# A change to a kernel

A Trainium2 kernel in raw Bass for eight cores. Each change is traced through the code before it is run; then its result is given, and at the end why.

## The inputs

From the reference program:

~~~python
kernel_name = 'mk_seq_preln_d1_jaxref_1024_0ae864'
def setup_inputs(seed: int = 0):
    np.random.seed(seed)
    _w = jnp.asarray
    def _L0_attn_setup():
        import jax, jax.numpy as jnp
        import numpy as np
        D_MODEL = 1024
        SCALE = float(np.sqrt(D_MODEL))
        key = jax.random.key(seed)
        k1, k2, k3 = jax.random.split(key, 3)
        input_data = jax.random.normal(k1, (4, 2048, D_MODEL), dtype=jnp.float32)
        qk = jax.random.normal(k2, (D_MODEL, D_MODEL), dtype=jnp.float32) / SCALE
        ov = jax.random.normal(k3, (D_MODEL, D_MODEL), dtype=jnp.float32) / SCALE
        return {'input_data': input_data, 'qk': qk, 'ov': ov}
    _L0_attn_in = _L0_attn_setup()
    def _L0_ffn_setup():
        import jax, jax.numpy as jnp
        import numpy as np
        from jax import lax
        DIM = 1024
        N_EXPERTS = 16
        TOPK = 4
        N_GROUPS = 4
        TOPK_GROUPS = 2
        ROUTE_SCALE = 1.0
        INTER = 512
        SHARED_INTER = 2 * INTER
        def _gate(x, gate_w):
            T = x.shape[0]
            logits = x @ gate_w.T
            scores = jax.nn.softmax(logits.astype(jnp.float32), axis=-1)
            original_scores = scores
            g = scores.reshape(T, N_GROUPS, N_EXPERTS // N_GROUPS)
            group_scores = g.max(axis=-1)
            _, gidx = lax.top_k(group_scores, TOPK_GROUPS)
            gmask = jnp.zeros_like(group_scores).at[jnp.arange(T)[:, None], gidx].set(1.0)
            masked = (g * gmask[..., None]).reshape(T, N_EXPERTS)
            _, indices = lax.top_k(masked, TOPK)
            weights = jnp.take_along_axis(original_scores, indices, axis=1)
            weights = weights * ROUTE_SCALE
            return (weights.astype(x.dtype), indices)
        key = jax.random.key(seed)
        ks = jax.random.split(key, 8)
        s = lambda fan_in: 1.0 / np.sqrt(fan_in)
        return {'x': jax.random.normal(ks[0], (2, 1024, DIM), dtype=jnp.float32), 'gate_w': jax.random.normal(ks[1], (N_EXPERTS, DIM), dtype=jnp.float32) * s(DIM), 'w1': jax.random.normal(ks[2], (N_EXPERTS, DIM, INTER), dtype=jnp.float32) * s(DIM), 'w2': jax.random.normal(ks[3], (N_EXPERTS, INTER, DIM), dtype=jnp.float32) * s(INTER), 'w3': jax.random.normal(ks[4], (N_EXPERTS, DIM, INTER), dtype=jnp.float32) * s(DIM), 'ws1': jax.random.normal(ks[5], (DIM, SHARED_INTER), dtype=jnp.float32) * s(DIM), 'ws2': jax.random.normal(ks[6], (SHARED_INTER, DIM), dtype=jnp.float32) * s(SHARED_INTER), 'ws3': jax.random.normal(ks[7], (DIM, SHARED_INTER), dtype=jnp.float32) * s(DIM)}
    _L0_ffn_in = _L0_ffn_setup()
    _d = {
        "L0_attn_input_data": _L0_attn_in["input_data"],
        "L0_attn_qk": _L0_attn_in["qk"],
        "L0_attn_ov": _L0_attn_in["ov"],
        "L0_ffn_gate_w": _L0_ffn_in["gate_w"],
        "L0_ffn_w1": _L0_ffn_in["w1"],
        "L0_ffn_w2": _L0_ffn_in["w2"],
        "L0_ffn_w3": _L0_ffn_in["w3"],
        "L0_ffn_ws1": _L0_ffn_in["ws1"],
        "L0_ffn_ws2": _L0_ffn_in["ws2"],
        "L0_ffn_ws3": _L0_ffn_in["ws3"],
    }
    _x0 = _d["L0_attn_input_data"]
    _d["L0_attn_input_data"] = jax.random.normal(jax.random.fold_in(jax.random.key(seed), 1), (2, 8192, 1024), dtype=_x0.dtype)
    del _x0
    return _d
~~~

## The kernel

This version passes the check below. Parts that the changes do not touch are left out, as marked.

~~~python
import contextlib
import numpy as np
import concourse.bass as bass
import concourse.mybir as mybir
from concourse.bass_utils import run_bass_kernel_spmd
F32 = mybir.dt.float32
BF16 = mybir.dt.bfloat16
I32 = mybir.dt.int32
U32 = mybir.dt.uint32
AF = mybir.ActivationFunctionType
ALU = mybir.AluOpType
AX = mybir.AxisListType
D = 1024
SEQ = 8192
NSLOT = 16
NT = NSLOT * 128
NPANEL = 8
PKT = 8
NEXP = 16
NEX2 = NEXP + 2
# ... lines 21 to 27 left out
NTILE = (TOPK * NT + NEXP * 127) // 128
NROW = NTILE * 128
NW = NEXP * 128
WCOL = 12288
CVW = 2048
# ... lines 33 to 37 left out
TAB = {}
# ... lines 39 to 43 left out
JOBS = []
for _p in range(NPANEL):
    for _m in range(2 * _p, NSLOT):
        JOBS.append((_p, _m))
# ... lines 48 to 66 stand in the diff
                order.append(("ftp", m))
            elif d == 5:
                order.append(("fov", m))
    for p in range(NPANEL):
        j0, n = FIRST[p], FIRST[p + 1] - FIRST[p]
        steps = max(n - 2, 3)
# ... lines 73 to 84 stand in the diff
                    nu += 1
            after(j)
    j = len(JOBS)
    order += [("ll", j - 1), ("pt", j - 1), ("pv", j - 2)]
    after(j)
    order.append(("pv", j - 1))
    for d in range(1, 6):
        after(j + d)
    return order
ORDER = attention_order()
SUSERS = [(what, k) for what, k in ORDER if what in ("qk", "fov")]
SUIX = {use: i for i, use in enumerate(SUSERS)}
class Once:
# ... lines 98 to 100 left out
    def wait_ge(self, sem, value):
        if value > self.got.get(sem.name, 0):
            self.eng.wait_ge(sem, value)
            self.got[sem.name] = value
def _bcast(ap, inner):
    return bass.AP(ap.tensor, ap.offset, [list(ap.ap[0]), list(ap.ap[1]), [0, inner]])
def b3(a, inner):
    return a.rearrange("p (a b) -> p a b", b=inner)
def build_program():
    nc = bass.Bass("TRN2", target_bir_lowering=False)
    x_seq = nc.dram_tensor("x_seq", [SEQ, D], F32, kind="ExternalInput").ap()
    x_own = nc.dram_tensor("x_own", [NSLOT, 128, D], F32, kind="ExternalInput").ap()
    maskd = nc.dram_tensor("mask", [128, 512], F32, kind="ExternalInput").ap()
    identd = nc.dram_tensor("ident", [128, 128], F32, kind="ExternalInput").ap()
    qk_img = nc.dram_tensor("qk_img", [128, 8 * D], F32, kind="ExternalInput").ap()
    ov_img = nc.dram_tensor("ov_img", [128, 8 * D], F32, kind="ExternalInput").ap()
    gwt_img = nc.dram_tensor("gwt_img", [128, 128], F32, kind="ExternalInput").ap()
# ... lines 118 to 125 stand in the diff
        def sem(name):
            return stk.enter_context(nc.semaphore(name))
        def sb(name, shape, dt, on=stk):
            return on.enter_context(nc.sbuf_tensor(name, shape, dt))
        def ps(name, shape, dt, on):
            return on.enter_context(nc.psum_tensor(name, shape, dt))
# ... lines 132 to 135 left out
        ACC = sb("ACC", [128, NSLOT * D], F32)
        IDB = sb("IDB", [128, 128], BF16)
        attn = contextlib.ExitStack()
        STG = sb("STG", [128, 3 * D], F32, attn)
        XOWNF = sb("XOWNF", [128, D], F32, attn)
        XLNBF = sb("XLNBF", [128, 2 * D], BF16, attn)
        MASKBB = sb("MASKBB", [128, 512], BF16, attn)
        def acc(m):
            return ACC[:, m * D:(m + 1) * D]
        def smc(c, n=1):
# ... lines 146 to 153 stand in the diff
        C_RSTD, C_NMR = 64, 80
        def lncell(lane, k):
            return smc(32 + 8 * lane + k)
        Q = sb("Q", [128, 8 * NT], BF16, attn)
        OVB = sb("OVB", [128, 8 * D], BF16, attn)
        KP = [sb(f"KP{i}", [128, 8 * 1024], BF16, attn) for i in range(2)]
# ... lines 160 to 174 stand in the diff
        q_mm, q_evv, q_eva = sem("q_mm"), sem("q_evv"), sem("q_eva")
        qk_done, mx_done, nm_step, nm_done = sem("qk_done"), sem("mx_done"), sem("nm_step"), sem("nm_done")
        al_done, ex_done, ll_done = sem("al_done"), sem("ex_done"), sem("ll_done")
        pt_done, pt_ev, pv_done, ac_done = sem("pt_done"), sem("pt_ev"), sem("pv_done"), sem("ac_done")
        f_in, f_rl, f_norm, f_mm, f_add = sem("f_in"), sem("f_rl"), sem("f_norm"), sem("f_mm"), sem("f_add")
        f_bn, f_tp, f_tev = sem("f_bn"), sem("f_tp"), sem("f_tev")
        def qsl(dch, lo, n):
            return Q[:, dch * NT + lo: dch * NT + lo + n]
        def kslice(buf, dch, lo, n):
# ... lines 184 to 201 stand in the diff
        def nresc(j):
# ... lines 203 to 220 stand in the diff
                if what == "qk":
                    w.wait_ge(ex_done, n + 1)
                else:
# ... lines 224 to 258 stand in the diff
                elif what == "fnorm":
# ... lines 260 to 266 stand in the diff
            g.dma_start(dst, src).then_inc(cv_done, 16)
        def att_vector(v):
            w = Once(v)
            w.wait_ge(consts_set, 4)
            def unit(u):
                lane = u % 2
                w.wait_ge(x_ld[u % 3], 16 * (u // 3 + 1))
                w.wait_ge(u_norm, u - 1)
                w.wait_ge(u_stat, 4 * u)
                v.bn_stats(BST[:, 0:6], stg(u)[:, 0:512]).then_inc(u_stat, 1)
                v.bn_stats(BST[:, 6:12], stg(u)[:, 512:1024]).then_inc(u_stat, 1)
                w.wait_ge(u_stat, 4 * u + 2)
# ... lines 279 to 284 stand in the diff
                S = PS_S[SUIX[("qk", j)] % 2]
                w.wait_ge(qk_done, j + 1)
                w.wait_ge(nm_done, j - 1)
# ... lines 288 to 291 left out
                else:
# ... lines 293 to 298 left out
                    w.wait_ge(ex_done, FIRST[p])
                    v.tensor_add(smc(C_NM + m), smc(C_NM + m), smc(C_TMD + par)).then_inc(nm_done, 1)
            def ll(j):
                p, m = JOBS[j]
# ... lines 303 to 305 left out
                else:
                    w.wait_ge(al_done, nresc(j))
                    w.wait_ge(ll_done, FIRST[p])
                    v.scalar_tensor_tensor(smc(C_LL + m), smc(C_LL + m), smc(C_ALPHA + j % 3),
                                           smc(C_RSUM + j % 2), ALU.mult, ALU.add).then_inc(ll_done, 1)
            def pv(j):
# ... lines 312 to 318 stand in the diff
                    v.scalar_tensor_tensor(acc(m), acc(m), smc(C_ALPHA + j % 3), PS_PV[:, :],
                                           ALU.mult, ALU.add).then_inc(ac_done, 1)
            def fnorm(m):
# ... lines 322 to 324 left out
            def fov(m):
                S = PS_S[SUIX[("fov", m)] % 2]
# ... lines 327 to 331 left out
                w.wait_ge(u_stat, 4 * NUNIT if m >= 14 else 0)
                v.bn_stats(FST[:, 0:6], acc(m)[:, 0:512]).then_inc(f_bn, 1)
                v.bn_stats(FST[:, 6:12], acc(m)[:, 512:1024]).then_inc(f_bn, 1)
                w.wait_ge(f_bn, 3 * m + 2)
                v.bn_aggr(MV[:, 2 * m: 2 * m + 2], FST[:, :]).then_inc(f_bn, 1)
# ... lines 337 to 346 stand in the diff
                elif what == "ll":
                    ll(k)
                elif what == "pv":
                    pv(k)
                elif what == "fnorm":
                    fnorm(k)
                elif what == "fov":
                    fov(k)
        def att_scalar(s):
            w = Once(s)
            w.wait_ge(consts_set, 4)
            def unit(u):
                lane = u % 2
                w.wait_ge(u_stat, 4 * u + 4)
                s.activation(lncell(lane, LNV), lncell(lane, VAR), AF.Ln,
                             bias=CONST[:, 2:3]).then_inc(u_scale, 1)
                w.wait_ge(u_scale, 3 * u + 1)
                s.activation(lncell(lane, RSTD), lncell(lane, LNV), AF.Exp,
                             scale=CONST[:, 1:2]).then_inc(u_scale, 1)
                w.wait_ge(u_scale, 3 * u + 2)
# ... lines 367 to 380 stand in the diff
                p, m = JOBS[j]
                par, ext = j % 2, width(j)
                S = PS_S[SUIX[("qk", j)] % 2]
# ... lines 384 to 394 left out
            def pt(j):
                w.wait_ge(pt_done, j + 1)
                w.wait_ge(pv_done, j - 2)
                s.copy(PTS[:, (j % 3) * 1024: (j % 3) * 1024 + width(j)],
                       PSPT[:, 0:width(j)]).then_inc(pt_ev, 1)
            def fnorm(m):
# ... lines 401 to 403 left out
                s.activation(FB, acc(m), AF.Identity, scale=smc(C_RL + m % 2)).then_inc(f_norm, 1)
            def ftp(m):
                w.wait_ge(f_tp, m + 1)
                w.wait_ge(f_mm, m)
                s.copy(FT, PSTP[:, :]).then_inc(f_tev, 1)
            for what, k in ORDER:
                if what == "unit":
                    unit(k)
# ... lines 412 to 418 stand in the diff
                elif what == "pt":
                    pt(k)
                elif what == "fnorm":
                    fnorm(k)
                elif what == "ftp":
                    ftp(k)
# ... lines 425 to 441 stand in the diff
                p, m = JOBS[j]
                k = SUIX[("qk", j)]
# ... lines 444 to 453 stand in the diff
                             start=True, stop=False)
                for bank in range(width(j) // 512):
                    for dch in range(8):
                        ins = t.matmul(S[:, bank * 512:(bank + 1) * 512], qsl(dch, m * 128, 128),
                                       kslice(p % 2, dch, bank * 512, 512),
                                       start=(dch == 0 and bank != mask_bank), stop=(dch == 7))
                ins.then_inc(qk_done, 1)
# ... lines 461 to 466 stand in the diff
                ins.then_inc(pt_done, 1)
            def pv(j):
                p, m = JOBS[j]
# ... lines 470 to 475 stand in the diff
                        ins = t.matmul(PS_PV[:, half * 512:(half + 1) * 512], PTS[:, lo: lo + 128],
                                       vslice(p % 2, kt, half * 512, 512),
                                       start=(kt == 0), stop=(kt == nkt - 1))
                ins.then_inc(pv_done, 1)
# ... lines 480 to 485 stand in the diff
                ins.then_inc(f_tp, 1)
            def fov(m):
                k = SUIX[("fov", m)]
                w.wait_ge(ovb_in, 16)
                w.wait_ge(f_tev, m + 1)
                s_free(w, k)
                for half in range(2):
                    for dch in range(8):
                        ins = t.matmul(PS_S[k % 2][:, half * 512:(half + 1) * 512],
                                       FT[:, dch * 128:(dch + 1) * 128],
                                       OVB[:, dch * D + half * 512: dch * D + (half + 1) * 512],
# ... lines 497 to 503 stand in the diff
                elif what == "pt":
                    pt(k)
                elif what == "pv":
                    pv(k)
                elif what == "ftp":
                    ftp(k)
                elif what == "fov":
# ... lines 511 to 517 left out
        pan.close()
        attn.close()
        SIL = sb("SIL", [128, 1024], F32)
        WBS = [sb(f"WBS{h}", [128, WCOL], BF16) for h in range(2)]
        XF = sb("XF", [128, 8 * NT], BF16)
        WB1 = sb("WB1", [128, WCOL], BF16)
        XIN = sb("XIN", [128, 4 * D], BF16)
        APRS = sb("APRS", [128, 4096], BF16)
        SCR = sb("SCR", [128, 2 * D], F32)
# ... lines 527 to 542 left out
        WIXF, EI, TRIF = SCR[:, 0:2 * NTILE], SCR[:, 1280:1280 + NTILE], SCR[:, D + 128:D + 256]
        XRL = WB1[:, 0:3 * D]
        HOTB, HOTJ, TOKV = XRL[:, 0:1024], XRL[:, 1024:1024 + 8 * NTILE], XRL[:, 1664:1664 + 16 * NTILE]
        GWF, POSF = SCR[:, D:D + 128], SCR[:, D:D + TOPK * NSLOT]
# ... lines 547 to 553 left out
        XT, AB, AT = SCRB[:, 0:2048], SCRB[:, 2048:3072], SCRB[:, 3072:4096]
        H1 = [ps(f"H1_{i}", [128, 512], F32, stk) for i in range(2)]
        H3 = [ps(f"H3_{i}", [128, 512], F32, stk) for i in range(2)]
        YP = ps("YP", [128, 1024], F32, stk)
        XTP = ps("XTP", [128, 1024], BF16, stk)
        low = contextlib.ExitStack()
        LOP = ps("LOP", [128, 1024], BF16, low)
        low.close()
        low = contextlib.ExitStack()
        RANK = ps("RANK", [128, 512], F32, low)
        low.close()
        ATP = ps("ATP", [128, 512], BF16, stk)
        SORT = RANK[:, 288:288 + 2 * NTILE]
        APR = [(APRS, XF)[g % 2][:, 0:4096] for g in range(4)]
        WB = [XF[:, 4096:4096 + WCOL], WB1[:, :], WBS[0][:, :], WBS[1][:, :]]
        YSB = [APRS[:, 0:4096].bitcast(F32), XF[:, 0:4096].bitcast(F32)]
        NG = 12
        def tab(name):
            at, n = TAB[name]
            return TABS[:, at:at + n]
        def spread(ap, *dims):
            return bass.AP(ap.tensor, ap.offset, [list(ap.ap[0])] + [list(d) for d in dims])
        def xrow(m):
            return XRL[:, (m % 3) * D:(m % 3 + 1) * D]
        def xfs(dch, m):
            at = (m // 4) * 4096 + dch * 512 + (m % 4) * 128
            return XF[:, at: at + 128]
        def scr(lane):
            return SCR[:, lane * D:(lane + 1) * D]
        def xlo(lane):
            return XLO[:, lane * D:(lane + 1) * D]
        def sil(k):
            return SIL[:, (k % 2) * 512:(k % 2) * 512 + 512]
        def xin(i):
            return XIN[:, (i % 4) * D:(i % 4 + 1) * D]
        def two(buf, i, n):
            return buf[:, (i % 2) * n:(i % 2) * n + n]
        def ys(i):
            return YSB[(i // 2) % 2][:, (i % 2) * D:(i % 2) * D + D]
# ... lines 593 to 599 stand in the diff
        g_mm, g_log = sem("g_mm"), sem("g_log")
        r_step, r_log, r_exp, r_sel = sem("r_step"), sem("r_log"), sem("r_exp"), sem("r_sel")
        r_rank, r_pos, r_wix = sem("r_rank"), sem("r_pos"), sem("r_wix")
        xn_out = [sem(f"xn_out{i}") for i in range(3)]
        hot_b, hot_j, tokv, sort_mm, tok_set = sem("hot_b"), sem("hot_j"), sem("tokv"), sem("sort_mm"), sem("tok_set")
        s_h1, s_h3, s_silu, s_mul = sem("s_h1"), sem("s_h3"), sem("s_silu"), sem("s_mul")
        s_y, z_ev = sem("s_y"), sem("z_ev")
        x_in = [sem(f"x_in{i}") for i in range(4)]
        w13_in = [sem(f"w13_in{i}") for i in range(4)]
        w2_in = [sem(f"w2_in{i}") for i in range(4)]
        x_tp, x_ev, h1_mm, h3_mm = sem("x_tp"), sem("x_ev"), sem("h1_mm"), sem("h3_mm")
        h_silu, h_mul, a_tp, a_ev = sem("h_silu"), sem("h_mul"), sem("a_tp"), sem("a_ev")
        y_mm, y_ev0, y_ev1 = sem("y_mm"), sem("y_ev0"), sem("y_ev1")
        y_out = [sem(f"y_out{i}") for i in range(4)]
        g_in, c_add = [sem(f"g_in{i}") for i in range(NG)], sem("c_add")
        o_out = [sem(f"o_out{i}") for i in range(4)]
        NHB = 32
        EARLY = 12
        def ffn_sync(s):
# ... lines 619 to 629 stand in the diff
            for i in range(NTILE):
                j = tile_of(i)
                s.wait_ge(y_ev0, i + 1)
# ... lines 633 to 637 left out
            for q in range(4):
                s.wait_ge(o_out[q], 16 * NSLOT // 4)
        def ffn_gpsimd(g):
# ... lines 641 to 648 stand in the diff
                    w.wait_ge(tok_set, 1)
                    for q in range(3):
                        w.wait_ge(xn_out[q], 16 * ((NSLOT - q + 2) // 3))
# ... lines 652 to 657 left out
            def weights(i, name):
                w.wait_ge(r_wix, 1)
                w.wait_ge(cv_done, 16 * NCONV)
                if i == 0:
                    w.wait_ge(s_h3, NHB)
                elif i == 1:
                    w.wait_ge(sort_mm, NSLOT)
                elif i < 4:
                    w.wait_ge(s_h3, NHB) if name == "w13" else w.wait_ge(s_y, 2 * NSLOT)
                elif name == "w13":
# ... lines 668 to 674 left out
                if name == "w13":
                    g.indirect_dma_start(WB[i % 4][:, 0:8192], None, wb13[0:NW, :], ix,
                                         bounds_check=last, oob_is_err=False).then_inc(w13_in[i % 4], 16)
                else:
                    g.indirect_dma_start(WB[i % 4][:, 8192:WCOL], None, wb2[0:NW, :], ix,
# ... lines 680 to 705 left out
        def ffn_vector(v):
            w = Once(v)
            rstd, nmr = smc(C_RSTD, NSLOT), smc(C_NMR, NSLOT)
            w.wait_ge(gw_in, 16)
# ... lines 710 to 712 left out
            w.wait_ge(tab_in, 32)
# ... lines 714 to 716 left out
            def split(m):
                lane = m % 2
                w.wait_ge(t_norm, m + 1)
                w.wait_ge(t_hi, m - 2)
                w.wait_ge(xn_out[m % 3], 16 * (m // 3))
                v.tensor_copy(xrow(m), scr(lane)).then_inc(t_split, 1)
                w.wait_ge(t_split, 2 * m + 1)
                w.wait_ge(g_mm, m - 1)
                v.tensor_sub(xlo(lane), scr(lane), xrow(m)).then_inc(t_split, 1)
# ... lines 726 to 757 left out
            step(v.reduce_max(rmax, b3(LOG[:, :], 16), axis=AX.X, negate=True))
            v.tensor_tensor(b3(LOG[:, :], 16), b3(LOG[:, :], 16), _bcast(rmax, 16), ALU.add).then_inc(r_log, 1)
            w.wait_ge(r_exp, 1)
            step(v.reduce_sum(rsum, b3(EXPS[:, :], 16), axis=AX.X))
            step(v.reciprocal(rsum, rsum))
            step(v.tensor_tensor(b3(GSC[:, :], 16), b3(EXPS[:, :], 16), _bcast(rsum, 16), ALU.mult))
            step(v.reduce_max(GMAX[:, :], b3(GSC[:, :], 4), axis=AX.X))
# ... lines 765 to 773 left out
            step(v.reduce_sum(GSEL[:, :], b3(WA, 4), axis=AX.X))
            step(v.tensor_scalar(GSEL[:, :], GSEL[:, :], 2.0, None, ALU.is_lt))
            step(v.tensor_tensor(b3(MS[:, :], 4), b3(GSC[:, :], 4), _bcast(GSEL[:, :], 4), ALU.mult))
# ... lines 777 to 788 left out
            for k in range(TOPK):
                i = v.tensor_tensor(b3(ONEHOT[:, k * GT:(k + 1) * GT], 16),
# ... lines 791 to 798 left out
            step(v.tensor_tensor(b3(WA, 16), _bcast(TOT, 16), spread(tab("j16"), (0, 16), (1, 16)), ALU.is_gt))
            step(v.reduce_sum(TE, b3(WA, 16), axis=AX.X))
            step(v.tensor_tensor(b3(WA, 16), b3(tab("lt16"), 16), spread(TE, (0, 16), (1, 16)), ALU.mult))
            step(v.reduce_sum(START, b3(WA, 16), axis=AX.X))
            step(v.tensor_tensor(END, START, TE, ALU.add))
            step(v.scalar_tensor_tensor(b3(WC, 16), spread(START, (0, NSLOT), (1, 16)), 128.0,
                                        b3(RANK[:, 0:GT], 16), ALU.mult, ALU.add))
# ... lines 806 to 848 left out
            step(v.tensor_tensor(b3(PROD[:, 0:TOPK * GT], GT), b3(ONEHOT[:, :], GT),
                                 spread(GSC[:, 0:1], (0, TOPK), (1, GT)), ALU.mult))
            step(v.reduce_sum(CK[:, :], b3(PROD[:, 0:TOPK * GT], 16), axis=AX.X))
            wrow, wsame = WIXF[:, 0:NTILE], WIXF[:, NTILE:2 * NTILE]
            step(v.tensor_tensor(b3(PROD[:, 0:16 * NTILE], 16), spread(END, (0, NTILE), (1, 16)),
                                 spread(tab("i128"), (1, NTILE), (0, 16)), ALU.is_le))
            step(v.reduce_sum(EI, b3(PROD[:, 0:16 * NTILE], 16), axis=AX.X))
# ... lines 856 to 899 left out
        def ffn_scalar(s):
# ... lines 901 to 907 left out
            def norm(m):
                lane = m % 2
# ... lines 910 to 912 left out
                s.activation(scr(lane), acc(m), AF.Identity, scale=rstd[:, m:m + 1],
                             bias=nmr[:, m:m + 1]).then_inc(t_norm, 1)
            def evac(m):
                at = (m // 4) * 4096
                w.wait_ge(t_hi, m + 1)
                s.copy(b3(XF[:, at:at + 4096], 512)[:, :, (m % 4) * 128:(m % 4 + 1) * 128],
                       b3(XTP[:, :], 128)).then_inc(t_hiev, 1)
# ... lines 920 to 934 left out
            def token_values(m):
                w.wait_ge(hot_j, m + 1)
                w.wait_ge(sort_mm, m - 1)
                w.wait_ge(tab_in, 32)
                src, dst = two(HOTJ, m, 4 * NTILE), b3(two(TOKV, m, 8 * NTILE), 2 * NTILE)
                s.activation(dst[:, :, 0:NTILE], b3(src, NTILE), AF.Identity, scale=tab("p")).then_inc(tokv, 1)
                s.activation(dst[:, :, NTILE:2 * NTILE], b3(src, NTILE), AF.Identity, scale=float(m)).then_inc(tokv, 1)
# ... lines 942 to 959 left out
        def ffn_tensor(t):
            w = Once(t)
            w.wait_ge(gw_split, 2)
            def tp(m):
                lane = m % 2
                w.wait_ge(t_split, 2 * m + 1)
                w.wait_ge(t_hiev, m)
                for dch in range(8):
                    i = t.transpose(XTP[:, dch * 128:(dch + 1) * 128],
                                    xrow(m)[:, dch * 128:(dch + 1) * 128], IDB[:, :])
                i.then_inc(t_hi, 1)
                w.wait_ge(t_split, 2 * m + 2)
                w.wait_ge(t_loev, m)
                for dch in range(8):
                    i = t.transpose(LOP[:, dch * 128:(dch + 1) * 128],
                                    xlo(lane)[:, dch * 128:(dch + 1) * 128], IDB[:, :])
                i.then_inc(t_lo, 1)
            def logits(m):
                lane = m % 2
# ... lines 979 to 982 left out
                for lo, goff in ((False, 0), (True, 0), (False, 128)):
                    for dch in range(8):
                        lhs = xlo(lane)[:, dch * 128:(dch + 1) * 128] if lo else xfs(dch, m)
                        i = t.matmul(YP[:, (m % 2) * 512:(m % 2) * 512 + 16], lhs,
                                     GW[:, goff + dch * 16: goff + (dch + 1) * 16],
                                     start=(n == 0), stop=(n == 23))
                        n += 1
                i.then_inc(g_mm, 1)
# ... lines 991 to 997 stand in the diff
                for ps_h, mm, off in ((H1[k % 2], s_h1, 0), (H3[k % 2], s_h3, 4096)):
                    for dch in range(8):
                        lo = off + dch * 512 + ich * 128
                        at = g * 4096 + dch * 512
                        i = t.matmul(ps_h[:, :], WBS[half][:, lo: lo + 128], XF[:, at: at + 512],
                                     start=(dch == 0), stop=(dch == 7))
                    i.then_inc(mm, 1)
            def shared_down(tt):
# ... lines 1006 to 1011 stand in the diff
                        lo = 8192 + (b % 4) * 1024 + h * 512
                        at = b * 512 + q * 128
                        i = t.matmul(YP[:, h * 512:(h + 1) * 512], APR[g][:, at: at + 128],
                                     WBS[b // 4][:, lo: lo + 512], start=(b == 0), stop=(b == 7))
# ... lines 1016 to 1029 left out
            for m in range(NSLOT):
                tp(m)
# ... lines 1032 to 1072 left out
            def tp_x(i):
                w.wait_ge(x_in[i % 4], 16 * (i // 4 + 1))
                w.wait_ge(x_ev, i)
                for dch in range(8):
                    ins = t.transpose(XTP[:, dch * 128:(dch + 1) * 128],
                                      xin(i)[:, dch * 128:(dch + 1) * 128], IDB[:, :])
                ins.then_inc(x_tp, 1)
            def tp_a(i):
# ... lines 1081 to 1083 left out
                for c in range(4):
                    ins = t.transpose(ATP[:, c * 128:(c + 1) * 128],
                                      two(AB, i, 512)[:, c * 128:(c + 1) * 128], IDB[:, :])
                ins.then_inc(a_tp, 1)
            def up(i):
# ... lines 1089 to 1094 left out
                for ps_h, mm, off in ((H1[i % 2], h1_mm, 0), (H3[i % 2], h3_mm, 4096)):
                    for dch in range(8):
                        ins = t.matmul(ps_h[:, :], two(XT, i, 1024)[:, dch * 128:(dch + 1) * 128],
                                       WB[i % 4][:, off + dch * 512: off + (dch + 1) * 512],
                                       start=(dch == 0), stop=(dch == 7))
                    ins.then_inc(mm, 1)
            def down(i):
# ... lines 1102 to 1104 left out
                for h, y_ev in ((0, y_ev0), (1, y_ev1)):
                    w.wait_ge(y_ev, i)
                    for c in range(4):
                        lo = 8192 + c * 1024 + h * 512
                        ins = t.matmul(YP[:, h * 512:(h + 1) * 512], two(AT, i, 512)[:, c * 128:(c + 1) * 128],
                                       WB[i % 4][:, lo: lo + 512], start=(c == 0), stop=(c == 3))
                    ins.then_inc(y_mm, 1)
# ... lines 1112 to 1128 left out
def _img_km(M, r):
    R_, C = M.shape
    assert R_ == r * 128
    return np.ascontiguousarray(M.reshape(r, 128, C).transpose(1, 0, 2))
_CACHED = []
def _get_nc():
    if not _CACHED:
        _CACHED.append(build_program())
    return _CACHED[0]
def kernel(L0_attn_input_data, L0_attn_qk, L0_attn_ov, L0_ffn_gate_w,
           L0_ffn_w1, L0_ffn_w2, L0_ffn_w3, L0_ffn_ws1, L0_ffn_ws2, L0_ffn_ws3):
    x = np.ascontiguousarray(np.asarray(L0_attn_input_data, dtype=np.float32))
    qk = np.asarray(L0_attn_qk, dtype=np.float32)
    ov = np.asarray(L0_attn_ov, dtype=np.float32)
    gw = np.asarray(L0_ffn_gate_w, dtype=np.float32)
    w1 = np.asarray(L0_ffn_w1, dtype=np.float32)
    w2 = np.asarray(L0_ffn_w2, dtype=np.float32)
    w3 = np.asarray(L0_ffn_w3, dtype=np.float32)
# ... lines 1147 to 1153 stand in the diff
    gt = [w3[e] for e in range(NEXP)] + [ws3[:, h * INTER:(h + 1) * INTER] for h in range(2)]
    dn = [w2[e] for e in range(NEXP)] + [ws2[h * INTER:(h + 1) * INTER, :] for h in range(2)]
    w_i = np.stack([np.concatenate([_img_km(u, 8).reshape(128, 4096), _img_km(v, 8).reshape(128, 4096),
                                    _img_km(d, 4).reshape(128, 4096)], 1) for u, v, d in zip(up, gt, dn)])
    ident = np.eye(128, dtype=np.float32)
    tab = np.zeros((128, NTAB), np.float32)
    def put(name, rows):
        at, n = TAB[name]
        tab[:, at:at + n] = rows
    put("i128", np.arange(128))
    put("j16", np.arange(16) * 128)
    put("p", np.arange(128)[:, None])
    put("lt4", (np.arange(4)[None, :] < np.arange(4)[:, None]).reshape(-1))
    put("lt16", (np.arange(16)[None, :] < np.arange(16)[:, None]).reshape(-1))
    put("tri", np.arange(128)[:, None] < np.arange(128)[None, :])
    in_maps = []
    for c in range(8):
        b, c4 = c // 4, c % 4
        xb = np.ascontiguousarray(x[b])
        xo = np.ascontiguousarray(xb.reshape(64, 128, D)[c4::4])
        jj = np.arange(512)[None, :]
        ii = np.arange(128)[:, None]
        mask = np.where(jj <= ii + 128 * c4, 0.0, -BIG).astype(np.float32)
        in_maps.append({
            "x_seq": xb, "x_own": xo, "mask": mask, "ident": ident,
            "qk_img": qk_i, "ov_img": ov_i, "gwt_img": gwt_i,
            "w_img": w_i, "tabs": tab,
# ... lines 1181 to 1183 left out
    out = np.empty((2, SEQ, D), dtype=np.float32)
    for c in range(8):
        b, c4 = c // 4, c % 4
        out[b].reshape(64, 128, D)[c4::4] = res.results[c]["out"]
    return out
~~~

## The check

Each version is built for the chip and then run in the instruction-level simulator with its race detector on. The run must end, and the outputs must be finite and agree with the reference within bounds. A version can fail by a data race, a semaphore race, a deadlock, NaN or inf, wrong values, a read of memory that it has not written, or a refusal by the build. The simulator fills memory that was never written with NaN and refuses most reads of bytes that still belong to an earlier tile.

## Change 1, to the kernel above

~~~diff
--- before.py
+++ after.py
@@ -48,19 +48,32 @@
 FIRST = [next(j for j, (p, m) in enumerate(JOBS) if p == q) for q in range(NPANEL)] + [len(JOBS)]
 NUNIT = NSLOT + NPANEL * PKT
 NQ = 32
-NCONV = NEX2 * WCOL // CVW
-NCONV_ATT = 92
+NCONV = NEXP * WCOL // CVW
+NCONV_ATT = 64
+UNITS = [("own", k) for k in range(4)]
+for _k in range(4):
+    UNITS += [("own", 4 + _k), ("key", 2 * _k), ("key", 2 * _k + 1)]
+NFRONT = len(UNITS)
+UNITS += [("own", _k) for _k in range(8, NSLOT)] + [("key", _k) for _k in range(PKT, NPANEL * PKT)]
+UIX = {use: n for n, use in enumerate(UNITS)}
+def finish_at(m):
+    return FIRST[m // 2] + m % 2 if m >= 2 else 14 + m
 def attention_order():
-    order = [("unit", u) for u in range(5)]
-    nu = 5
-    for g in range(NQ):
+    order = [("unit", 0), ("unit", 1), ("tp", 0), ("unit", 2), ("tp", 1), ("unit", 3), ("tp", 2)]
+    for n in range(4, NFRONT):
+        order += [("unit", n), ("tp", n - 1)]
+        if 5 <= n < 13:
+            order.append(("q", n - 5))
+    order.append(("tp", NFRONT - 1))
+    nu = NFRONT
+    for g in range(8, 16):
         order.append(("q", g))
-        while nu < 5 + (19 * (g + 1)) // NQ:
+        if g % 2:
             order.append(("unit", nu))
             nu += 1
     def after(j):
         for m in range(NSLOT):
-            d = j - (FIRST[m // 2] + m % 2)
+            d = j - finish_at(m)
             if d == 3:
                 order.append(("fnorm", m))
             elif d == 4:
@@ -73,12 +86,20 @@
         for i in range(n):
             j = j0 + i
             order.append(("qk", j))
+            if p == 0 and 1 <= i < 9:
+                order.append(("q", 14 + 2 * i))
             if j >= 1:
                 order.append(("ll", j - 1))
                 order.append(("pt", j - 1))
             if j >= 2:
                 order.append(("pv", j - 2))
-            if p < NPANEL - 1 and i >= 1:
+            if p == 0:
+                if 1 <= i < 9:
+                    order.append(("q", 15 + 2 * i))
+                if i < 12:
+                    order.append(("unit", nu))
+                    nu += 1
+            elif p < NPANEL - 1 and i >= 1:
                 want = NSLOT + (p + 1) * PKT + min((PKT * i + steps - 1) // steps, PKT)
                 while nu < want:
                     order.append(("unit", nu))
@@ -118,8 +139,8 @@
     w_img = nc.dram_tensor("w_img", [NEX2, 128, WCOL], F32, kind="ExternalInput").ap()
     tabs = nc.dram_tensor("tabs", [128, NTAB], F32, kind="ExternalInput").ap()
     out_d = nc.dram_tensor("out", [NSLOT, 128, D], F32, kind="ExternalOutput").ap()
-    wb13 = nc.dram_tensor("wb13", [NEX2 * 128, 8192], BF16).ap()
-    wb2 = nc.dram_tensor("wb2", [NEX2 * 128, 4096], BF16).ap()
+    wb13 = nc.dram_tensor("wb13", [NEXP * 128, 8192], BF16).ap()
+    wb2 = nc.dram_tensor("wb2", [NEXP * 128, 4096], BF16).ap()
     xn_d = nc.dram_tensor("xn_d", [NT, D], BF16).ap()
     ys_d = nc.dram_tensor("ys_d", [NROW, D], F32).ap()
     with contextlib.ExitStack() as stk:
@@ -146,8 +167,6 @@
             return SM[:, c:c + n]
         def stg(i):
             return STG[:, (i % 3) * D:((i % 3) + 1) * D]
-        def xlnb(lane):
-            return XLNBF[:, lane * D:(lane + 1) * D]
         C_NM, C_LL = 0, 16
         MEAN, VAR, NMEAN, LNV, RSTD, NMR = range(6)
         C_NRM, C_TMD, C_ALPHA, C_RSUM, C_RL = 48, 52, 54, 57, 59
@@ -160,15 +179,22 @@
         VP = [sb(f"VP{i}", [128, 8 * 1024], BF16, attn) for i in range(2)]
         PBF = sb("PBF", [128, 2048], BF16, attn)
         PTS = sb("PTS", [128, 3072], BF16, attn)
-        XLNT, QKB = KP[1], VP[1]
+        QKB = OVB
+        XLNT = ACC[:, 12 * D:16 * D].bitcast(BF16)
+        ROWS = ACC[:, 10 * D:12 * D].bitcast(BF16)
         FB, FT = XLNBF[:, 0:D], XLNBF[:, D:2 * D]
         pan = contextlib.ExitStack()
         PS_S = [ps("PS_SE", [128, 1024], F32, pan), ps("PS_SO", [128, 1024], F32, pan)]
         PS_PV = ps("PS_PV", [128, 1024], F32, pan)
         PSPT = ps("PSPT", [128, 1024], BF16, pan)
+        alias = contextlib.ExitStack()
+        PSQ = ps("PSQ", [128, 512], F32, alias)
+        alias.close()
         PSTP = ps("PSTP", [128, 1024], BF16, pan)
         consts_set, cv_done = sem("consts_set"), sem("cv_done")
-        idb_in, mask_in, ovb_in, qkb_in = sem("idb_in"), sem("mask_in"), sem("ovb_in"), sem("qkb_in")
+        idb_in, mask_in, ovb_in = sem("idb_in"), sem("mask_in"), sem("ovb_in")
+        qkb_in = [sem(f"qkb_in{i}") for i in range(4)]
+        o_tp, o_ev = sem("o_tp"), sem("o_ev")
         x_ld = [sem(f"x_ld{i}") for i in range(3)]
         u_stat, u_scale, u_norm = sem("u_stat"), sem("u_scale"), sem("u_norm")
         xt_in = [sem(f"xt_in{i}") for i in range(8)]
@@ -184,18 +210,20 @@
             return KP[buf][:, dch * 1024 + lo: dch * 1024 + lo + n]
         def vslice(buf, kt, lo, n):
             return VP[buf][:, kt * 1024 + lo: kt * 1024 + lo + n]
-        def unit_row(u):
-            if u < NSLOT:
-                return vslice(0, u % 8, 0, 1024)
-            g = u - NSLOT
-            return vslice((g // PKT) % 2, g % PKT, 0, 1024)
-        def unit_cols(u):
-            if u < NSLOT:
-                at = ((u // 4) % 2) * 4096
-                return b3(XLNT[:, at: at + 4096], 512)[:, :, (u % 4) * 128:(u % 4 + 1) * 128]
-            g = u - NSLOT
-            kt = g % PKT
-            return b3(KP[(g // PKT) % 2][:, :], 1024)[:, :, kt * 128:(kt + 1) * 128]
+        def unit_row(n):
+            kind, k = UNITS[n]
+            if kind == "own":
+                return ROWS[:, (k % 4) * D:(k % 4 + 1) * D]
+            return vslice((k // PKT) % 2, k % PKT, 0, 1024)
+        def unit_cols(n):
+            kind, k = UNITS[n]
+            if kind == "own":
+                at = ((k // 4) % 2) * 4096
+                return b3(XLNT[:, at: at + 4096], 512)[:, :, (k % 4) * 128:(k % 4 + 1) * 128]
+            kt = k % PKT
+            return b3(KP[(k // PKT) % 2][:, :], 1024)[:, :, kt * 128:(kt + 1) * 128]
+        def q_out(g):
+            return PS_PV[:, (g % 2) * 512:(g % 2) * 512 + 512] if g < 16 else PSQ[:, :]
         def width(j):
             p, m = JOBS[j]
             return 512 if m == 2 * p else 1024
@@ -203,18 +231,18 @@
             return max(j + 1 - FIRST[1], 0)
         def last_job(m):
             return FIRST[m // 2] + m % 2
-        def transposed(w, u):
-            w.wait_ge(xt_in[u % 8], 16 * (u // 8 + 1))
-        def cols_free(w, u):
-            if u < NSLOT:
-                if u >= 8:
-                    w.wait_ge(q_mm, 8 * (u // 4 - 1))
-                return
-            p = (u - NSLOT) // PKT
-            if p == 1:
-                w.wait_ge(q_mm, NQ)
-            if p >= 2:
-                w.wait_ge(qk_done, FIRST[p - 1])
+        def transposed(w, n):
+            if n < NFRONT:
+                w.wait_ge(o_ev, n + 1)
+            else:
+                w.wait_ge(xt_in[n % 8], 16 * ((n - NFRONT) // 8 + 1))
+        def cols_free(w, n):
+            kind, k = UNITS[n]
+            if kind == "own":
+                if k >= 8:
+                    w.wait_ge(q_mm, 8 * (k // 4 - 1))
+            elif k >= 2 * PKT:
+                w.wait_ge(qk_done, FIRST[k // PKT - 1])
         def s_free(w, k):
             if k >= 2:
                 what, n = SUSERS[k - 2]
@@ -224,35 +252,38 @@
                     w.wait_ge(f_add, n + 1)
         def att_sync(s):
             w = Once(s)
-            def transpose(u):
-                w.wait_ge(u_norm, u + 1)
-                cols_free(w, u)
-                s.dma_start_transpose(unit_cols(u), unit_row(u)).then_inc(xt_in[u % 8], 16)
-            for u in range(NUNIT + 3):
-                if u >= 3:
-                    transpose(u - 3)
-                if u < NUNIT:
-                    src = x_own[u] if u < NSLOT else x_seq[(u - NSLOT) * 128:(u - NSLOT + 1) * 128, :]
-                    s.dma_start(stg(u), src).then_inc(x_ld[u % 3], 16)
+            def transpose(n):
+                w.wait_ge(u_norm, n + 1)
+                cols_free(w, n)
+                if n >= NFRONT + 8:
+                    transposed(w, n - 8)
+                s.dma_start_transpose(unit_cols(n), unit_row(n)).then_inc(xt_in[n % 8], 16)
+            for n in range(NUNIT + 3):
+                if NFRONT <= n - 3:
+                    transpose(n - 3)
+                if n < NUNIT:
+                    kind, k = UNITS[n]
+                    w.wait_ge(u_norm, n - 2)
+                    src = x_own[k] if kind == "own" else x_seq[k * 128:(k + 1) * 128, :]
+                    s.dma_start(stg(n), src).then_inc(x_ld[n % 3], 16)
         def att_gpsimd(g):
             g.memset(SM[:, :], 0.0).then_inc(consts_set, 1)
             g.memset(CONST[:, 0:1], 1.0 / 32.0).then_inc(consts_set, 1)
             g.memset(CONST[:, 1:2], -0.5).then_inc(consts_set, 1)
             g.memset(CONST[:, 2:3], EPS).then_inc(consts_set, 1)
             g.dma_start(IDB[:, :], identd).then_inc(idb_in, 16)
-            g.dma_start(QKB[:, :], qk_img).then_inc(qkb_in, 16)
+            for q in range(4):
+                cols = slice(q * 2048, (q + 1) * 2048)
+                g.dma_start(QKB[:, cols], qk_img[:, cols]).then_inc(qkb_in[q], 16)
             g.dma_start(MASKBB[:, :], maskd).then_inc(mask_in, 16)
-            g.dma_start(OVB[:, :], ov_img).then_inc(ovb_in, 16)
             w = Once(g)
             c = 0
             for what, k in ORDER:
-                if what == "q":
-                    if k % 3 == 2 and c < 8:
-                        w.wait_ge(q_mm, k + 1)
-                        convert(g, c)
-                        c += 1
+                if (what, k) == ("q", NQ - 1):
+                    w.wait_ge(q_mm, NQ)
+                    g.dma_start(OVB[:, :], ov_img).then_inc(ovb_in, 16)
                 elif what == "qk":
-                    while c < NCONV_ATT and (c - 8) * len(JOBS) < (k + 1) * (NCONV_ATT - 8):
+                    while c < NCONV_ATT and c * (len(JOBS) - FIRST[1]) < (k + 1 - FIRST[1]) * NCONV_ATT:
                         w.wait_ge(qk_done, k + 1)
                         convert(g, c)
                         c += 1
@@ -260,7 +291,7 @@
                     w.wait_ge(f_add, k)
                     g.dma_start(XOWNF[:, :], x_own[k]).then_inc(f_in, 16)
         def convert(g, c):
-            n, lo = (NEXP + c // 6) % NEX2, (c % 6) * CVW
+            n, lo = c // 6, (c % 6) * CVW
             src = w_img[n][:, lo: lo + CVW]
             rows = slice(n * 128, (n + 1) * 128)
             dst = wb13[rows, lo: lo + CVW] if lo < 8192 else wb2[rows, lo - 8192: lo - 8192 + CVW]
@@ -279,6 +310,9 @@
                 v.bn_aggr(SM[:, 32 + 8 * lane: 34 + 8 * lane], BST[:, :]).then_inc(u_stat, 1)
                 w.wait_ge(u_stat, 4 * u + 3)
                 v.tensor_scalar(lncell(lane, NMEAN), lncell(lane, MEAN), -1.0, None, ALU.mult).then_inc(u_stat, 1)
+            def tp(n):
+                w.wait_ge(o_tp, n + 1)
+                v.tensor_copy(unit_cols(n), b3([PSTP, PSPT][n % 2][:, :], 128)).then_inc(o_ev, 1)
             def softmax(j):
                 p, m = JOBS[j]
                 par, ext = j % 2, width(j)
@@ -312,7 +346,8 @@
                 p, m = JOBS[j]
                 w.wait_ge(pv_done, j + 1)
                 if p == 0:
-                    w.wait_ge(q_evv, NQ // 2)
+                    if m >= 10:
+                        w.wait_ge(q_mm, NQ)
                     v.tensor_copy(acc(m), PS_PV[:, :]).then_inc(ac_done, 1)
                 else:
                     w.wait_ge(ac_done, FIRST[p])
@@ -337,10 +372,12 @@
             for what, k in ORDER:
                 if what == "unit":
                     unit(k)
+                elif what == "tp":
+                    tp(k)
                 elif what == "q":
                     if k % 2:
                         w.wait_ge(q_mm, k + 1)
-                        v.tensor_scalar(qsl(k % 8, (k // 8) * 512, 512), PS_PV[:, 512:1024],
+                        v.tensor_scalar(qsl(k % 8, (k // 8) * 512, 512), q_out(k),
                                         CONST[:, 0:1], None, ALU.mult).then_inc(q_evv, 1)
                 elif what == "qk":
                     softmax(k)
@@ -367,14 +404,14 @@
                 s.activation(lncell(lane, NMR), lncell(lane, RSTD), AF.Identity,
                              scale=lncell(lane, NMEAN)).then_inc(u_scale, 1)
                 w.wait_ge(u_scale, 3 * u + 3)
-                if 8 <= u < 24:
-                    transposed(w, u - 8)
-                if u >= NSLOT:
-                    p = (u - NSLOT) // PKT
-                    if p == 1:
-                        w.wait_ge(q_mm, NQ)
-                    if p >= 2:
-                        w.wait_ge(pv_done, FIRST[p - 1])
+                kind, k = UNITS[u]
+                if kind == "own":
+                    if k >= 8:
+                        transposed(w, UIX[("own", k - 4)])
+                    elif k >= 4:
+                        w.wait_ge(o_tp, UIX[("own", k - 4)] + 1)
+                elif k >= 2 * PKT:
+                    w.wait_ge(pv_done, FIRST[k // PKT - 1])
                 s.activation(unit_row(u), stg(u), AF.Identity, scale=lncell(lane, RSTD),
                              bias=lncell(lane, NMR)).then_inc(u_norm, 1)
             def softmax(j):
@@ -412,7 +449,7 @@
                 elif what == "q":
                     if k % 2 == 0:
                         w.wait_ge(q_mm, k + 1)
-                        s.activation(qsl(k % 8, (k // 8) * 512, 512), PS_PV[:, 0:512], AF.Identity,
+                        s.activation(qsl(k % 8, (k // 8) * 512, 512), q_out(k), AF.Identity,
                                      scale=CONST[:, 0:1]).then_inc(q_eva, 1)
                 elif what == "qk":
                     softmax(k)
@@ -425,17 +462,27 @@
         def att_tensor(t):
             w = Once(t)
             w.wait_ge(idb_in, 16)
+            def tp(n):
+                w.wait_ge(u_norm, n + 1)
+                w.wait_ge(o_ev, n - 1)
+                for dch in range(8):
+                    ins = t.transpose([PSTP, PSPT][n % 2][:, dch * 128:(dch + 1) * 128],
+                                      unit_row(n)[:, dch * 128:(dch + 1) * 128], IDB[:, :])
+                ins.then_inc(o_tp, 1)
             def qproj(g):
                 sg, ech = g // 8, g % 8
-                w.wait_ge(qkb_in, 16)
-                for u in range(4 * sg, 4 * sg + 4):
-                    transposed(w, u)
-                if g >= 2:
+                w.wait_ge(qkb_in[ech // 2], 16)
+                for k in range(4 * sg, 4 * sg + 4):
+                    transposed(w, UIX[("own", k)])
+                if 2 <= g < 16:
                     w.wait_ge(q_evv if g % 2 else q_eva, g // 2)
+                elif g == 16:
+                    w.wait_ge(o_ev, NFRONT)
+                elif g > 16:
+                    w.wait_ge(q_eva if g % 2 else q_evv, (g + 1) // 2)
                 for dch in range(8):
                     at = (sg % 2) * 4096 + dch * 512
-                    ins = t.matmul(PS_PV[:, (g % 2) * 512:(g % 2) * 512 + 512],
-                                   QKB[:, dch * D + ech * 128: dch * D + (ech + 1) * 128],
+                    ins = t.matmul(q_out(g), QKB[:, ech * D + dch * 128: ech * D + (dch + 1) * 128],
                                    XLNT[:, at: at + 512], start=(dch == 0), stop=(dch == 7))
                 ins.then_inc(q_mm, 1)
             def qk(j):
@@ -444,10 +491,10 @@
                 S = PS_S[k % 2]
                 mask_bank = m - 2 * p if m - 2 * p < 2 else None
                 w.wait_ge(mask_in, 16)
-                w.wait_ge(q_evv, NQ // 2)
-                w.wait_ge(q_eva, NQ // 2)
-                for u in range(NSLOT + p * PKT, NSLOT + (p + 1) * PKT):
-                    transposed(w, u)
+                w.wait_ge(q_evv, 4 * (m // 4 + 1))
+                w.wait_ge(q_eva, 4 * (m // 4 + 1))
+                for k in range(p * PKT, (p + 1) * PKT):
+                    transposed(w, UIX[("key", k)])
                 s_free(w, k)
                 if mask_bank is not None:
                     t.matmul(S[:, mask_bank * 512:(mask_bank + 1) * 512], IDB[:, :], MASKBB[:, :],
@@ -461,6 +508,7 @@
             def pt(j):
                 w.wait_ge(ex_done, j + 1)
                 w.wait_ge(pt_ev, j)
+                w.wait_ge(o_ev, NFRONT)
                 for kt in range(width(j) // 128):
                     lo = (j % 2) * 1024 + kt * 128
                     ins = t.transpose(PSPT[:, kt * 128:(kt + 1) * 128], PBF[:, lo: lo + 128], IDB[:, :])
@@ -470,6 +518,8 @@
                 nkt = width(j) // 128
                 w.wait_ge(pt_ev, j + 1)
                 w.wait_ge(ac_done, j)
+                w.wait_ge(q_evv, 8)
+                w.wait_ge(q_eva, 8)
                 for kt in range(nkt):
                     for half in range(2):
                         lo = (j % 3) * 1024 + kt * 128
@@ -480,6 +530,7 @@
             def ftp(m):
                 w.wait_ge(f_norm, m + 1)
                 w.wait_ge(f_tev, m)
+                w.wait_ge(q_evv, NQ // 2)
                 for dch in range(8):
                     ins = t.transpose(PSTP[:, dch * 128:(dch + 1) * 128],
                                       FB[:, dch * 128:(dch + 1) * 128], IDB[:, :])
@@ -497,7 +548,9 @@
                                        start=(dch == 0), stop=(dch == 7))
                 ins.then_inc(f_mm, 1)
             for what, k in ORDER:
-                if what == "q":
+                if what == "tp":
+                    tp(k)
+                elif what == "q":
                     qproj(k)
                 elif what == "qk":
                     qk(k)
@@ -593,7 +646,8 @@
         def gbuf(n):
             b = n % NG
             return WBS[b // 6][:, (b % 6) * 2 * D:(b % 6 + 1) * 2 * D].bitcast(F32)
-        gw_in, tab_in, sw_in = sem("gw_in"), sem("tab_in"), [sem("sw_in0"), sem("sw_in1")]
+        gw_in, tab_in = sem("gw_in"), sem("tab_in")
+        s13_in, s2_in = [sem("s13_in0"), sem("s13_in1")], [sem("s2_in0"), sem("s2_in1")]
         gw_split, t_const = sem("gw_split"), sem("t_const")
         t_ln, t_norm, t_split = sem("t_ln"), sem("t_norm"), sem("t_split")
         t_hi, t_hiev, t_lo, t_loev = sem("t_hi"), sem("t_hiev"), sem("t_lo"), sem("t_loev")
@@ -619,11 +673,6 @@
             s.dma_start(GWF, gwt_img).then_inc(gw_in, 16)
             s.dma_start(TABS[:, :], tabs[:, 0:NTAB - 128]).then_inc(tab_in, 16)
             s.dma_start(TRIF, tabs[:, NTAB - 128:NTAB]).then_inc(tab_in, 16)
-            s.wait_ge(cv_done, 16 * 12)
-            for h in range(2):
-                n = NEXP + h
-                s.dma_start(WBS[h][:, 0:8192], wb13[n * 128:(n + 1) * 128, :]).then_inc(sw_in[h], 16)
-                s.dma_start(WBS[h][:, 8192:WCOL], wb2[n * 128:(n + 1) * 128, :]).then_inc(sw_in[h], 16)
             for m in range(NSLOT):
                 s.wait_ge(t_split, 2 * m + 1)
                 s.dma_start(xn_d[m * 128:(m + 1) * 128, :], xrow(m)).then_inc(xn_out[m % 3], 16)
@@ -641,8 +690,12 @@
             w = Once(g)
             last = g.to_reg(NW - 1)
             g.memset(ONES[:, :], 1.0).then_inc(t_const, 1)
+            for h in range(2):
+                g.dma_start(WBS[h][:, 0:8192], w_img[NEXP + h][:, 0:8192]).then_inc(s13_in[h], 16)
+            for h in range(2):
+                g.dma_start(WBS[h][:, 8192:WCOL], w_img[NEXP + h][:, 8192:WCOL]).then_inc(s2_in[h], 16)
             for c in range(NCONV_ATT, NCONV):
-                w.wait_ge(t_norm, c - NCONV_ATT + 1)
+                w.wait_ge(t_norm, (c - NCONV_ATT) // 2 + 1)
                 convert(g, c)
             def rows(i):
                 if i == 0:
@@ -991,7 +1044,7 @@
             def shared_up(k):
                 g, b = k // 8, k % 8
                 half, ich = b // 4, b % 4
-                w.wait_ge(sw_in[half], 32)
+                w.wait_ge(s13_in[half], 16)
                 w.wait_ge(t_hiev, 4 * g + 4)
                 w.wait_ge(s_silu, k - 1)
                 w.wait_ge(s_mul, k - 1)
@@ -1006,6 +1059,8 @@
                 g, q = tt // 4, tt % 4
                 w.wait_ge(g_log, NSLOT)
                 w.wait_ge(s_mul, 8 * g + 8)
+                w.wait_ge(s2_in[0], 16)
+                w.wait_ge(s2_in[1], 16)
                 for h in range(2):
                     w.wait_ge(z_ev, 2 * (tt - 1) + h + 1)
                     for b in range(8):
@@ -1147,7 +1202,7 @@
     ws1 = np.asarray(L0_ffn_ws1, dtype=np.float32)
     ws2 = np.asarray(L0_ffn_ws2, dtype=np.float32)
     ws3 = np.asarray(L0_ffn_ws3, dtype=np.float32)
-    qk_i = _img_km(qk, 8).reshape(128, 8 * D)
+    qk_i = np.ascontiguousarray(_img_km(qk, 8).reshape(128, 8, 8, 128).transpose(0, 2, 1, 3)).reshape(128, 8 * D)
     ov_i = _img_km(ov, 8).reshape(128, 8 * D)
     gwt_i = _img_km(np.ascontiguousarray(gw.T), 8).reshape(128, 128)
     up = [w1[e] for e in range(NEXP)] + [ws1[:, h * INTER:(h + 1) * INTER] for h in range(2)]
~~~

### Trace

1. The hunks in order.
- Constants: `NCONV` becomes 16·12288/2048 = 96 and `NCONV_ATT` 64. `UNITS`, `UIX`, `NFRONT` and `finish_at` are new.
- `attention_order`: a front of units with "tp" items, and q 16..31 moved into panel 0.
- `wb13`/`wb2` shrink to 16 experts.
- `xlnb` is removed. `QKB` aliases `OVB`; `XLNT` aliases acc 12..15; `ROWS` aliases acc 10..11; `PSQ` aliases `PSTP`.
- Semaphores: `qkb_in[4]`, `o_tp`, `o_ev`.
- `unit_row`, `unit_cols`, `transposed` and `cols_free` go by `UNITS`.
- Sync: front DMA transposes dropped, load waits added.
- Gpsimd: qk in quarters, late OVB load, new convert pacing.
- Vector, scalar and tensor: tp, q and new waits.
- FFN: shared weights come straight from `w_img` on `s13_in`/`s2_in`.
- Host: `qk_i` is permuted.

2. Counts. `UNITS` is own 0..3, then four groups (own 4+k, key 2k, key 2k+1), so `NFRONT` = 16. Own 8..15 are units 16..23 and keys 8..63 are units 24..79, 80 in all = `NUNIT`. The order emits units 0..15, then 16..19 with odd q of 8..15, then 20..31 for i = 0..11 of panel 0. Panel 1 then wants 32 + min(...), starting from nu = 32. q 0..7 come at n = 5..12, q 8..15 next, and 14+2i / 15+2i for i = 1..8 give 16..31. Every item occurs once.

3. Do the q inputs exist in time? q0 follows tp(4), so own 0..3 are transposed. q8..15 need own 7, which is unit 13, and tp(15) precedes them. q16 needs units 16..19. q24 comes at i = 5 and needs units 20..23, emitted at i = 0..3. `qproj` also waits on each `transposed`. Closed.

4. Front transposes. Tensor tp(n) waits `u_norm` n+1 and `o_ev` n-1, so the evacuation of n-2 from the same one of PSTP/PSPT is done. Vector tp waits `o_tp` n+1 and copies [128,8,128] bf16 from PSUM to bf16 SBUF, a legal read. For n=0 the bank is PSTP, for n=15 PSPT. Later, `pt` waits `o_ev` 16 before reusing PSPT. Closed.

5. Can PSQ collide with PSTP? PS_SE, PS_SO, PS_PV and PSPT take seven banks; PSQ takes the eighth, is closed, and PSTP gets that bank. q16 waits `o_ev` 16. For g=17, `q_eva` 9 covers evens 0..16; for g=18, `q_evv` 9 covers odds 1..17; for g=31, `q_eva` 16. `ftp` waits `q_evv` 16, the evacuation of q31. The single buffer is serialised throughout.

6. PS_PV: q0..15 alternate halves. g=2 waits `q_eva` 1, g=15 waits `q_evv` 7. `pv` waits 8 on each, which covers all sixteen. The removed vector wait is covered by `pv_done`, since tensor `pv` itself waited.

7. Q columns: `qk` waits 4·(m//4+1) on both counters. m=0 needs q0..7, m=8 needs 12 on each (q0..23, q23 at i=4), and m=12 needs q31, emitted at i=8 before qk(12). Closed.

8. ROWS slots. Own 4 waits `o_tp` 1 (own 0, unit 0); own 5 waits `o_tp` 2. Own 8 waits `o_ev` 5 (own 4 is unit 4). Own 12 waits xt_in[0] ≥ 16, the transpose of unit 16. The slot's last reader is done each time. XLNT halves: own 8..11 wait `q_mm` 8 and own 12..15 wait `q_mm` 16, in `cols_free`.

9. Does panel 0's accumulator write overtake XLNT or ROWS? `if m >= 10: w.wait_ge(q_mm, NQ)` precedes the copy to acc(10..15). q_mm 32 follows every XLNT read, and each qproj waited for the transposes that read ROWS. acc(0..9) are not aliased. Closed.

10. QKB in OVB. Four DMAs fill columns 2048q, which hold ech 2q and 2q+1; `qkb_in[ech // 2]` matches. The host's transpose(0,2,1,3) gives [p, ech, dch, 128], and the matmul reads `ech * D + dch * 128`. OVB is reloaded at ("q",31) after `q_mm` 32, and `fov` waits `ovb_in`. Closed.

11. Sync loop. Load n waits `u_norm` n-2, so unit n-3 has left the STG slot, including front units without a DMA transpose. Transpose 24 waits transpose 16 on xt_in[0] at 16; transpose 79 waits xt_in[7] at 16·((71-16)//8+1) = 112, an exact earlier count. All DMA transposes remain on the SP queue; the Trainium skill's DMA page warns of transposes on two streams. KP[1]/VP[1] for keys 8..15 have no earlier user now that XLNT and QKB left them. Key 16 waits `qk_done` 16 for columns and `pv_done` 16 for rows.

12. A cycle in panel 0? Tensor runs qk(j), q(14+2i), pt(j-1), pv(j-2), q(15+2i). The last waits scalar's evacuation of q(14+2i), which lies behind softmax(j), which needs qk(j), already issued. Even q waits vector's odd evacuation from the preceding iteration. Vector's unit waits loads; sync waits at most `q_mm` 16, `u_norm` and, on `xt_in`, its own earlier transposes up to that point. Scalar unit 23 waits the transpose of unit 19, issued before load 22. pv(10) in vector comes at i=12, after q31 at i=8. For p=1, unit 32 is emitted at j=17 after pv(15). No cycle.

13. Deferred finish: m = 0..3 finish at 14, 15, 16, 17, so fnorm at 17..20. Could fnorm(2) overwrite C_RL of m=0? after(19) emits fov(0), ftp(1), fnorm(2). PE's fov(0) waits `f_tev` 1, hence `f_norm` 1. The exact vector wait in fov and fnorm is left out, but fov(0) must await `f_mm` to read PS_S, which places the scalar read earlier. Gpsimd's XOWNF load waits `f_add` k and only delays conversions. f_* counts still run in m order.

14. Conversions. In attention k < 16 gives a right side ≤ 0, so none; at k=71, c·56 < 56·64 gives c = 64. The FFN does 64..95 with waits (c-64)//2+1 up to 16 = NSLOT norms. c//6 spans 0..15, four chunks to wb13 and two to wb2, all rows within 2048. `weights` waits 16·96, the full total, so the shared semaphore is read only at its end.

15. Shared weights: gpsimd casts F32 to BF16, which SWDGE allows. `shared_up` waits `s13_in[half]` 16; `shared_down` waits both `s2_in`. Later expert loads into WBS wait `s_h3` NHB for w13 and `s_y` 32 for w2, after the reads. The barrier between the two phases is in left-out lines; the printed FFN's GWF load into SCR likewise starts without a wait. The removed `cv_done` wait guarded the DRAM copy, no longer used.

16. Weighing: no fault followed from any step. The riskiest new access is PSQ in PSTP's bank, closed by `w.wait_ge(o_ev, NFRONT)` at g=16 and `w.wait_ge(q_evv, NQ // 2)` in `ftp`; next is XLNT in the accumulator, closed by the `q_mm` wait for m ≥ 10. The residue is the left-out lines. The forecast is a pass.

Verdict before the run: it passes the check (chance of passing: 88 in 100).

### Result

The version deadlocked.

~~~text
DeadlockException: Deadlock detected!
simulate(): machine quiescent with 5 timeline(s) still parked — deadlock:
  Core 0: DVE waits for PE, PE waits for ACT, ACT waits for DVE.
  Core 0: DVE is stuck at I-727 (EventSemaphore, just before kernel.py:322): qk_done (Sem128) is 0 and must be >= 1. PE I-3976 (Matmult, kernel.py:504) would add 1, but comes 9 instructions after I-3967, where PE is stuck; 71 more instructions would add to it.
  Core 0: PE is stuck at I-3967 (EventSemaphore, just before kernel.py:500): ex_done (Sem133) is 0 and must be >= 6. ACT I-2488 (Activation, kernel.py:430) would add 1, but comes 1 instruction after I-2487, where ACT is stuck; 71 more instructions would add to it.
  Core 0: ACT is stuck at I-2487 (EventSemaphore, just before kernel.py:430): nm_done (Sem131) is 0 and must be >= 1. DVE I-730 (TensorCopy, kernel.py:325) would add 1, but comes 3 instructions after I-727, where DVE is stuck; 71 more instructions would add to it.
  Core 0: PL is stuck at I-346 (EventSemaphore, just before kernel.py:284): q_mm (Sem125) is 16 and must be >= 32. PE I-4005 (Matmult, kernel.py:485) would add 1, but comes 38 instructions after I-3967, where PE is stuck; 15 more instructions would add to it.
  Core 0: SP is stuck at I-94 (EventSemaphore, just before kernel.py:260): u_norm (Sem116) is 20 and must be >= 21. ACT I-2497 (Activation, kernel.py:415) would add 1, but comes 10 instructions after I-2487, where ACT is stuck; 59 more instructions would add to it.
~~~

## Trying a fix

PE stands in front of kernel.py:500, the mask matmul of `qk(0)`, and wants ex_done at 6 while DVE still wants qk_done at 1. The only such wait there is `s_free(w, k)`. `qk` sets `k = SUIX[("qk", j)]`, which is 0 for job 0, but the change's `for k in range(p * PKT, (p + 1) * PKT):` rebinds it and leaves 7. `s_free` then reads `SUSERS[5]`, which is ("qk", 5), and waits for ex_done 5 + 1 = 6. ACT needs nm_done 1, DVE needs qk_done 1, so the three wait in a ring; PL and SP only follow. A repair must hand `s_free` the job's own index. Renaming the loop variable does that at the slip itself. `qproj` also loops over `k`, but uses only `g` afterwards, and needs no change.

~~~diff
--- before.py
+++ after.py
@@ -494,6 +494,6 @@
                 w.wait_ge(q_evv, 4 * (m // 4 + 1))
                 w.wait_ge(q_eva, 4 * (m // 4 + 1))
-                for k in range(p * PKT, (p + 1) * PKT):
-                    transposed(w, UIX[("key", k)])
+                for key in range(p * PKT, (p + 1) * PKT):
+                    transposed(w, UIX[("key", key)])
                 s_free(w, k)
                 if mask_bank is not None:
~~~

With `k` kept, `qk(0)` and `qk(1)` wait for no earlier user of the S buffers, and every later job waits for the user two places before it. The transposes awaited stay the same, and no count or space changes. The risk is a fault behind the first hang: the run never reached q 16 to 31, `PSQ`, the late `OVB` load or the second phase. Recounted, their printed waits close, so a pass is likely. Chance of passing: 88 in 100.

The patched version passed the check.

The run confirms that the hang is gone and that the parts behind it pass together; no run tested those hunks singly, and the patched version was not run on a chip. The patch cures the fault and gives up no overlap and no part of the change. One reading needs correcting: `qproj` does not use "only `g` afterwards", since its matmul also takes `sg` and `ech`; it never reads `k` there.

## Why change 1 failed

The rule comes from the code: a Python loop variable overwrites the function's local of the same name and keeps its last value after the loop. The earlier loop in `qk` ran over `u`, which left the index intact. A chip would hang too: the Trainium skill's page on debugging hangs lists an unsatisfiable set of semaphore waits as a cause of a kernel hang.

The trace in hindsight. Step 12 went wrong, in "needs qk(j), already issued" and "No cycle": it took qk(0) as issued without evaluating the waits ahead of its matmuls. Step 7 ran only the `q_evv`/`q_eva` waits of `qk`, and no step visited `s_free(w, k)`, although the diff hunk shows it right below the new loop, and also shows `S = PS_S[k % 2]` above it. Putting in j = 0 would have shown the wait before any softmax had run. Step 16's "no fault followed from any step" falls with that. Step 12's point about the even and odd q evacuations holds, as do the counts of steps 2 and 7.

To carry over. When a change adds a loop or renames a loop variable inside a function, check whether that name already holds a value used after the loop, and evaluate the following wait for the first trip with the value the loop leaves behind.
